# A change to a kernel

A Trainium2 kernel in raw Bass. Each change is traced through the code before it is run; then its result is given, and at the end why.

## The inputs

From the reference program:

~~~python
kernel_name = 'mk_gnn_resnorm_d4_gnn_r64_5759e9'
~~~

The reference program's inputs, by name, type and shape:

~~~text
x: float32 [100000, 32]
src: int32 [25000]
dst: int32 [25000]
edge_attr3_2x32: float32 [25000, 2, 32]
edge_attr_3: float32 [25000, 3]
edge_attr_32: float32 [25000, 32]
edge_weight: float32 [25000]
L0_gnn_w1: float32 [1, 64]
L0_gnn_b1: float32 [64]
L0_gnn_w2: float32 [64, 384]
L0_gnn_b2: float32 [384]
L2_gnn_W1: float32 [96, 64]
L2_gnn_b1: float32 [64]
L2_gnn_W2: float32 [64, 32]
L2_gnn_b2: float32 [32]
L3_gnn_W1: float32 [32, 32]
L3_gnn_b1: float32 [32]
L3_gnn_W2s: float32 [32, 64]
L3_gnn_b2s: float32 [64]
L3_gnn_W2d: float32 [32, 64]
L3_gnn_b2d: float32 [64]
L3_gnn_attn: float32 [1, 2, 32]
~~~

## The kernel

This version passes the check below. Parts that the changes do not touch are left out, as marked.

~~~python
from contextlib import ExitStack
from functools import partial
from math import pi, sqrt
import concourse.bass as bass
from concourse import mybir
N_NODES, FEAT = 100000, 32
N_EDGES = 25000
P = 128
T = -(-N_EDGES // P)
E_PAD = P * T
FULL = N_EDGES // T
EVEN = FULL // 16 * 16
# ... lines 13 to 15 left out
HI = -(-(N_NODES >> LOG_LO) // 16) * 16
# ... lines 17 to 26 left out
ENDS = 8
# ... lines 28 to 31 left out
FIRST_OUT = [12, 24]
TOP = -(-T // 8) * 8
SLOTS = 2
# ... lines 35 to 37 left out
GATHER_CHUNK = 28
CHUNKS = T // GATHER_CHUNK
SHORT_AFTER = 5
HIST_UNITS = GATHER_CHUNK // 2
HIST_SLOTS = HIST_UNITS // 2
QUADS = T // 4
EARLY = CHUNKS - 1
# ... lines 45 to 51 stand in the diff
D_CHUNKS = N_NODES // (P * D_ROWS)
D_TAIL = N_NODES - D_CHUNKS * P * D_ROWS
TAIL_P, TAIL_ROWS = D_TAIL // 4, 4
# ... lines 55 to 57 left out
D_UNITS = D_ROWS // UNIT_ROWS
# ... lines 59 to 69 left out
def gnn_kernel(nc, x, src, dst, r_feat, rel, edge_attr, edge_weight, w1, b1, w2, b2,
               m_w1, m_b1, m_w2, m_b2, g_w1, g_b1, g_w2s, g_b2s, g_w2d, g_b2d, attn, out):
    f32, i32, f16 = mybir.dt.float32, mybir.dt.int32, mybir.dt.float16
    ALU, ACT, AX = mybir.AluOpType, mybir.ActivationFunctionType, mybir.AxisListType.X
    with ExitStack() as ctx:
# ... lines 75 to 86 left out
        A_dst = sb("A_dst", [P, T, FEAT])
# ... lines 88 to 91 left out
        def edge_rows(words, width):
            return words[:, 0:T * width].rearrange("p (t f) -> p t f", f=width)
        msg_words = sb("A_msg", [P, T * (FEAT + 1) + 4])
        tmp_words = sb("A_tmp", [P, T * (FEAT + 1)])
        A_msg, msg_wide = edge_rows(msg_words, FEAT), edge_rows(msg_words, FEAT + 1)
# ... lines 97 to 142 left out
        idx_next = sb("idx_next", [P, T], i32)
# ... lines 144 to 186 left out
        src_rows = [sem(f"src_rows_{c}") for c in range(CHUNKS)]
        dst_rows = [sem(f"dst_rows_{c}") for c in range(CHUNKS)]
# ... lines 189 to 204 left out
        table_ready, table_stored = sem("table_ready"), sem("table_stored")
# ... lines 206 to 211 left out
        first_hop_ready, first_hop_out = sem("first_hop_ready"), sem("first_hop_out")
        sums2_in = [sem(f"sums2_in_{c}") for c in range(CHUNKS)]
        short_in = sem("short_in")
        acc_ready = sem("acc_ready")
        sums_in = [sem(f"sums_in_{c}") for c in range(CHUNKS)]
# ... lines 217 to 233 left out
        f_centered, f_squared, f_var, f_std = sem("f_centered"), sem("f_squared"), sem("f_var"), sem("f_std")
# ... lines 235 to 265 left out
        kept, run, before, run_end, spare = cv(P, T), cv(P, T), cv(P, T), cv(P, T), cv(P, TOP)
# ... lines 267 to 301 left out
        edge_no = small2[:, 0, :].bitcast(i32)
# ... lines 303 to 311 left out
        def bcast(ap, n):
            return ap.unsqueeze(len(ap.shape)).to_broadcast(list(ap.shape) + [n])
# ... lines 314 to 317 left out
        def pipeline(eng, *steps, after={}, loop=False, head=0):
            lag = len(steps) - 1
            def turn(i, parity):
                for k, step in enumerate(steps):
                    if step is None or isinstance(i, int) and not 0 <= i - k < QUADS:
# ... lines 323 to 325 left out
            while i < QUADS + lag:
                end = min([t for t in after if t >= i] + [QUADS - 1]) + 1
                pairs = (end - i) // 2
                if loop and i > lag + head and i % 2 == 0 and pairs > 1:
# ... lines 330 to 333 left out
                else:
                    turn(i, i % 2)
                    i += 1
# ... lines 337 to 349 stand in the diff
        def maxima_until(c):
            return weights_until(c) + ENDS if c >= 0 else 0
        assert maxima_until(EARLY - 1) < T
        HOOKS = dict(soft_max=12, exp_scores=13, weights=13, exp_rows=14, normalise=15, turn=16, take_turned=17, product=18,
                     take_product=19, sums=20, add=21, square=22, variance=23, root=24, scale=25)
        def in_time(hooks):
            after, late = {}, []
            last = QUADS + SLOTS - 1
            timed = [(CHUNK_QUADS * c + HOOKS[name], partial(part, c)) for name, part, chunks in hooks for c in chunks]
            for t, step in sorted(timed, key=lambda hook: hook[0]):
                if t <= last:
                    after.setdefault(t, []).append(step)
# ... lines 362 to 371 stand in the diff
                for step, lag, times in steps:
# ... lines 373 to 378 stand in the diff
                body(0, 0, 0, P, D_ROWS)
                body(1, 0, 1, P, D_ROWS)
                first = 1
            if last > first:
                with eng.Fori(first, last) as i:
                    body(i * 2, i, 0, P, D_ROWS)
                    body(i * 2 + 1, i, 1, P, D_ROWS)
            if tail:
                body(D_CHUNKS - 1, D_CHUNKS // 2, 0, P, D_ROWS)
                body(D_CHUNKS, D_CHUNKS // 2, 1, TAIL_P, TAIL_ROWS)
        def node_rows(ap, c, parts):
            if parts == P:
                return ap[bass.ds(c * (P * D_ROWS), P * D_ROWS), :].rearrange("(p r) f -> p r f", p=P)
            return ap[D_CHUNKS * P * D_ROWS:N_NODES, :].rearrange("(p r) f -> p r f", p=parts)
        def node_units(slot, n_rows):
            if n_rows == TAIL_ROWS:
                return [(0, slot, TAIL_ROWS)]
# ... lines 396 to 398 left out
        def _(sp):
# ... lines 400 to 417 left out
            sp.dma_start(wide[:, 0:T * FEAT], flat(A_dst[:])).then_inc(zeros_stored, 16)
            sp.dma_start(wide[:, T * FEAT:], A_dst[:, 0:T // FEAT + 1, :].rearrange("p t f -> p (t f)")[:, 0:T]).then_inc(zeros_stored, 16)
            for zeroed in (edge_sums, edge_sums2, tables[2]):
                sp.dma_start(zeroed.rearrange(main3, t=T), A_dst[:]).then_inc(zeros_stored, 16)
# ... lines 422 to 437 left out
            def x_parts(c):
                return (P, D_ROWS) if c < D_CHUNKS else (TAIL_P, TAIL_ROWS)
            def load_x(c):
                parts, n_rows = x_parts(c)
                if c >= X_SLOTS:
                    sp.wait_ge(x_copied, c - X_SLOTS + 1)
                sp.dma_start(x_in[0:parts, c % X_SLOTS, 0:n_rows, :], node_rows(x, c, parts)).then_inc(x_loaded[c % X_SLOTS], 16)
            def store_x(c):
                parts, n_rows = x_parts(c)
                sp.wait_ge(x_copied, c + 1)
                sp.dma_start(node_rows(x_pos, c, parts), x_out[0:parts, c % XP_SLOTS, 0:n_rows, :]
# ... lines 449 to 458 left out
            full_rows = D_CHUNKS * P * D_ROWS
            sp.dma_start(node_pos[:, 0:D_CHUNKS * D_ROWS].rearrange("p (c r) -> p c r", r=D_ROWS),
                         pos_table[0:full_rows, :].rearrange("(c p r) a -> p c (r a)", p=P, r=D_ROWS)).then_inc(node_pos_in, 16)
            sp.dma_start(node_pos[0:TAIL_P, D_CHUNKS * D_ROWS:D_CHUNKS * D_ROWS + TAIL_ROWS],
                         pos_table[full_rows:N_NODES, :].rearrange("(p r) a -> p (r a)", r=TAIL_ROWS)).then_inc(node_pos_in, 16)
            for c in range(D_CHUNKS + 1):
                store_x(c)
                if c + X_SLOTS <= D_CHUNKS:
# ... lines 467 to 473 stand in the diff
                sp.dma_start(n_x[0:parts, slot, 0:n_rows, :], node_rows(x, c, parts)).then_inc(n_loaded[slot], 16)
            sp.wait_ge(short_ready, 1)
            n = sp.value_load(n_short[0:1, 0:1], min_val=0, max_val=T)
            sp.wait_ge(gather_ok, 2)
            node_chunks(sp, load_nodes, 0, 1, False)
            exchange(0, tmp_wide)
            ahead = [1] + [last + 1 for _, last, _ in NODE_PAIRS[:2]] + [D_CHUNKS // 2]
            node_chunks(sp, load_nodes, ahead[0], ahead[1], False)
            sp.wait_ge(table_ready, parts_until(1))
# ... lines 483 to 487 left out
            node_chunks(sp, load_nodes, ahead[1], ahead[2], False)
            sp.wait_ge(table_ready, parts_until(2))
            with sp.If(n2 > FEW2):
                sp.dma_start(tables[2].rearrange(main3, t=T), A_msg).then_inc(table_stored, 16)
            with sp.Else():
                sp.dma_start(tables[2].rearrange(main3, t=T)[:, 0:FEW2, :], A_msg[:, FEW:FEW + FEW2, :]).then_inc(table_stored, 16)
            node_chunks(sp, load_nodes, ahead[2], ahead[3], True)
# ... lines 495 to 497 left out
            for c in range(CHUNKS):
                sp.dma_start(chunk(A_msg, c), chunk(edge_sums.rearrange(main3, t=T), c)).then_inc(sums_in[c], 16)
            sp.wait_ge(hop_done, 16 * FEWEST2 * 3)
            sp.wait_ge(short_in, 5)
            for c in range(CHUNKS):
                sp.dma_start(chunk(A_tmp, c), chunk(edge_sums2.rearrange(main3, t=T), c)).then_inc(sums2_in[c], 16)
            exchange(3, A_dst)
            for a, b in PIECES:
# ... lines 506 to 512 stand in the diff
                for a, b in PIECES:
                    sp.dma_start(rf[a:b, slot], edges[a * T:b * T, :].rearrange("(p t) f -> p t f", t=T)
# ... lines 515 to 518 left out
            assert REST % 4 == 0 and true_quads % 2 == 1 and QUADS % 2 == 1
# ... lines 520 to 524 left out
            for i in range((true_quads + 1) // 2, QUADS // 2):
                for slot in range(SLOTS):
                    load_rf(i * 2 + slot, slot, 0)
            load_rf(QUADS - 1, 0, 0)
            sp.wait_ge(scattered, 16 * T)
        @block.gpsimd
        def _(pool):
# ... lines 532 to 552 left out
            pool.affine_select(out=ident[:], in_=ident[:], compare_op=ALU.not_equal, fill=1.0, base=0,
# ... lines 554 to 597 left out
            for k in range(XP_SLOTS):
                pool.wait_ge(x_stored[k], 16 * len(range(k, D_CHUNKS + 1, XP_SLOTS)))
# ... lines 600 to 645 left out
            pool.wait_ge(table_stored, 16 * parts_until(0))
            pool.wait_ge(gather_ok, 2)
            short_columns(take_short(lambda t: msg_wide[:, t, :], tables[0], idx_short), few_done, range(FEWEST),
                          keep=lambda t: max(t - 24, 0) // 15)
            first_out = put_short(edge_sums, out_short, lambda t: A_sum[:, t, :])
            pool.wait_ge(first_hop_ready, 1)
            short_columns(first_out, first_hop_out, range(FIRST_OUT[0]))
            pool.wait_ge(table_stored, 16 * parts_until(1))
# ... lines 654 to 659 stand in the diff
            second_columns(take_short(lambda t: A_msg[:, t, :], tables[2], idx2))
            short_columns(first_out, first_hop_out, range(FIRST_OUT[1], FEWEST))
            pool.wait_ge(acc_ready, 1)
            second_columns(put_short(edge_sums2, out2, lambda t: A_tmp[:, t, :]))
            for k in (3, 4):
                pool.wait_ge(table_stored, 16 * parts_until(k))
                pool.wait_ge(gather_ok, k + 2)
                for q in range(QUADS):
# ... lines 668 to 676 left out
                    first = 4 * (quad_of(q) if k == 3 else q)
                    gather(lambda t: A_src[:, t, :], tables[k], pos_i, edge_limit, lambda t: here,
                           range(first, first + 4))
            for slot in range(SLOTS):
                pool.wait_ge(n_stored[slot], 16 * (D_CHUNKS // 2 + 1))
            for i, c in enumerate(LAST_ORDER):
                pool.wait_ge(final_ready, i + 1)
                for t in range(c * GATHER_CHUNK, (c + 1) * GATHER_CHUNK):
                    pool.indirect_dma_start(
                        out=out, out_offset=bass.IndirectOffsetOnAxis(ap=out_i[:, t:t + 1], axis=0),
                        in_=A_dst[:, t, :], in_offset=None, bounds_check=node_limit,
                        oob_is_err=False).then_inc(scattered, 16)
        @block.scalar
        def _(act):
            done = {"root": 0, "square": 0, "norm": 0}
            def next_root(scale, bias=None):
                done["root"] += 1
                act.wait_ge(var_ready, done["root"])
# ... lines 695 to 702 stand in the diff
                def take_root(i):
                    act.wait_ge(f_var, base + i + 1)
                    nc.scalar.activation(chunk(std, order[i]), chunk(stat, order[i]), ACT.Sqrt, scale=scale,
                                         bias=bias[:]).then_inc(f_std, 1)
                return square, take_root
            def norm(of, scale=1.0 / FEAT, bias=eps_t):
                in_turn(*norm_steps(of, scale=scale, bias=bias))
            def next_square(of):
                done["square"] += 1
                act.wait_ge(centered, done["square"])
# ... lines 713 to 715 left out
            for i in range(T // GATHER_CHUNK):
                for k in range(HIST_UNITS):
# ... lines 718 to 723 left out
                    nc.scalar.activation(lo_hot[:, 2 * slot + 1, :], far, ACT.Relu, scale=-1.0,
                                         bias=ones[:, 0:1]).then_inc(lo_ready, 1)
            def copy_x(c):
                parts, n_rows = (P, D_ROWS) if c < D_CHUNKS else (TAIL_P, TAIL_ROWS)
                to = x_out[0:parts, c % XP_SLOTS, 0:n_rows, :]
# ... lines 729 to 734 left out
                nc.scalar.copy(to[:, :, FEAT], node_pos[0:parts, c * D_ROWS:c * D_ROWS + n_rows])
                nc.scalar.copy(to[:, :, 0:FEAT], x_in[0:parts, c % X_SLOTS, 0:n_rows, :]).then_inc(x_copied, 1)
# ... lines 737 to 758 left out
            for u in range(T // 2):
# ... lines 760 to 763 left out
                nc.scalar.activation(hidT[:, u % PAIRS_DEEP, :], ew_all[:, q % EW_SLOTS, slot * 2 * P:(slot + 1) * 2 * P], ACT.Relu,
                                     bias=b1col[:], scale=w1col[:]).then_inc(hid_ready, 1)
# ... lines 766 to 770 left out
            norm(A_dst, ONE_VAR / FEAT, one_eps)
            act.wait_ge(gather_ok, 2)
            nc.scalar.copy(msg_wide[:, FEW:T, 0:FEAT], same[:, 0:1].unsqueeze(2).to_broadcast([P, T - FEW, FEAT])).then_inc(msg_cleared, 1)
# ... lines 774 to 776 left out
            def unit_sizes(c, j):
                return c % SLOTS, P if c < D_CHUNKS else TAIL_P, c * D_UNITS + j
            def bring_rows(c, j, s, nr):
                slot, parts, u = unit_sizes(c, j)
                width = (nr // 4) * parts
                act.wait_ge(n_turned, u + (1 + SLOTS * D_UNITS))
                act.wait_ge(n_mm, u + 1)
                nc.scalar.copy(n_xT[:, s, 0:width], banks[s][:, 0:width]).then_inc(n_xt, 1)
            def take_products(i, c, j, s, nr):
                slot, parts, u = unit_sizes(c, j)
                n, r = nr * FEAT, j * UNIT_ROWS
                act.wait_ge(n_mm, u + (1 + SLOTS))
                nc.scalar.activation(n_q[0:parts, slot, r:r + nr, :].rearrange("p r f -> p (r f)"),
                                     node_products(i, 0)[0:parts, 0:n], ACT.Square)
                if j == 0 and c >= SLOTS:
                    act.wait_ge(n_stored[slot], c // SLOTS * 16)
                nc.scalar.copy(n_o[0:parts, slot, r:r + nr, :].rearrange("p r f -> p (r f)"),
                               node_products(i, 1)[0:parts, 0:n]).then_inc(n_bank, 1)
            def node_norms(c):
                slot = c % SLOTS
                parts, n_rows = (P, D_ROWS) if c < D_CHUNKS else (TAIL_P, TAIL_ROWS)
                var, dev = n_s[0:parts, 4 * slot, 0:n_rows], n_s[0:parts, 4 * slot + 1, 0:n_rows]
                def node_root(k, scale, eps):
                    act.wait_ge(n_var, c * 2 + k)
                    nc.scalar.activation(dev, var, ACT.Sqrt, scale=scale, bias=eps[0:parts]).then_inc(n_std, 1)
                def node_square(half):
                    rows = slice(half * (n_rows // 2), (half + 1) * (n_rows // 2))
                    act.wait_ge(n_z, 2 * c + half + 1)
                    nc.scalar.activation(n_q[0:parts, slot, rows, :], n_o[0:parts, slot, rows, :],
                                         ACT.Square).then_inc(n_zsq, 1)
                def node_store():
                    node_root(2, 1.0 / FEAT, eps_t)
                    act.wait_ge(n_out, c + 1)
# ... lines 810 to 817 stand in the diff
                for i in range(len(units) + NODE_LAG):
                    if i < len(units):
                        bring_rows(*units[i])
                    if norms:
                        norms.pop(0)()
                    k = i - NODE_LAG
                    if k >= 0:
                        take_products(k, *units[k])
                        if k + 1 == len(units) or units[k + 1][0] != units[k][0]:
# ... lines 827 to 836 stand in the diff
            norm(A_dst)
            for slot in range(SLOTS):
                act.wait_ge(n_stored[slot], 16 * (D_CHUNKS // 2 + 1))
# ... lines 840 to 844 left out
                nc.scalar.copy(catT[:, slot, :], banks[slot][0:96, :]).then_inc(e_catT, 1)
            def hidden(q, slot):
                act.wait_ge(e_h, q + (1 + SLOTS))
# ... lines 848 to 866 stand in the diff
            act.wait_ge(table_stored, 16 * parts_until(4))
            def copy_turned3(q, slot):
                act.wait_ge(a_turned, q + (1 + SLOTS))
                act.wait_ge(a_mm, q + 1)
                nc.scalar.copy(catT3[:, slot, :], banks[slot][0:HF + 1, :]).then_inc(a_catT, 1)
            def slope(q, slot):
                act.wait_ge(a_mm, q + (1 + SLOTS))
                act.wait_ge(a_used, q + 1)
                nc.scalar.activation(leaky[:, slot], banks[2 + slot][:].rearrange("p (t g) -> p t g", t=4)
                                     [:, :, HF:2 * HF], ACT.Copy, scale=NEG_SLOPE).then_inc(a_act, 1)
                act.wait_ge(res_mm, q + (1 + SLOTS))
                nc.scalar.copy(A_dst[:, bass.ds(q * 4, 4), :], banks[4 + slot][:, 0:P].rearrange("p (t f) -> p t f", f=FEAT)
# ... lines 879 to 882 left out
            def exp_scores(c):
                act.wait_ge(exp_req, c + 1)
                at = slice(weights_until(c - 1), weights_until(c))
                nc.scalar.activation(pair_c[:, at, :], pair_c[:, at, :], ACT.Exp).then_inc(exp_done, 1)
            def exp_last_scores():
                act.wait_ge(exp_req, EARLY + 1)
                nc.scalar.activation(pair_c[:, 0:ENDS, :], pair_c[:, 0:ENDS, :], ACT.Exp)
                at = slice(weights_until(EARLY - 1), T)
# ... lines 891 to 894 left out
            def take_turned(width, n):
                act.wait_ge(msg_turned, n)
                if width > 512:
                    nc.scalar.copy(msgT[:, 512:width], banks[7][:, 0:width - 512])
                width = min(width, 512)
                nc.scalar.copy(msgT[:, 0:width], banks[6][:, 0:width]).then_inc(msg_T, 1)
            def take_product(columns, n):
                act.wait_ge(msg_mm, n)
                to = A_msg[:, columns, :].rearrange("p t f -> p (t f)")
                width = min(to.shape[1], 512)
                if to.shape[1] > 512:
                    nc.scalar.copy(to[:, 512:], banks[7][:, 0:to.shape[1] - 512])
                nc.scalar.copy(to[:, 0:width], banks[6][:, 0:width]).then_inc(msg_out, 1)
            def take_sums(c):
                act.wait_ge(msg_mm, c + 1)
                if c == 0:
                    act.wait_ge(run_ready, 1)
# ... lines 912 to 918 stand in the diff
            def columns_of(c):
                return slice(c * GATHER_CHUNK, (c + 1) * GATHER_CHUNK)
            first, early = slice(0, ENDS), range(EARLY)
            square, take_root = norm_steps(A_dst, A_msg, LAST_ORDER)
            n_long_reg = act.value_load(n_long[0:1, 0:1], min_val=0, max_val=E_PAD)
            with act.If(n_long_reg > ENDS):
# ... lines 925 to 939 left out
                in_turn(square, take_root)
            with act.Else():
                after, late = in_time([
# ... lines 943 to 945 left out
                    ("square", lambda c: square(c - 1), early[1:]), ("root", lambda c: take_root(c - 1), early[1:])])
                pipeline(act, None, copy_turned3, slope, after=after)
                for part in late:
                    part()
# ... lines 950 to 955 left out
                take_product(first, EARLY + 2)
                for i in (CHUNKS - 2, CHUNKS - 1):
                    square(i)
                    take_root(i)
# ... lines 960 to 962 left out
        def _(pe):
# ... lines 964 to 966 left out
            def seam(width):
                seams["n"] += 1
                pe.wait_ge(ends_ready, 3 + seams["n"])
                turn(banks[6][0:width, 0:P], end_col[:, 0:width], P).then_inc(ends_turned, 1)
                pe.wait_ge(carry_ready, seams["n"])
                turn(banks[7][:, 0:width], seam_shift[0:width, :], width).then_inc(carry_turned, 1)
            pe.wait_ge(consts_ready, 1)
            half = HI // 2
# ... lines 975 to 996 left out
            for h in range(2):
                of = node_count[:, h * half:(h + 1) * half]
                nc.tensor.matmul(banks[2 + h][:, 0:half], upto, of, start=True, stop=True)
                last = nc.tensor.matmul(banks[4 + h][:, 0:half], all_ones, of, start=True, stop=True)
# ... lines 1001 to 1031 left out
            turn(banks[6][0:1, 0:P], spare[:, 0:1], P).then_inc(count_turned, 1)
            for i in range(SHORT_AFTER * GATHER_CHUNK // 4, QUADS):
                radial_pair(i)
# ... lines 1035 to 1042 stand in the diff
                    slot, parts = c % SLOTS, P if c < D_CHUNKS else TAIL_P
                    if j == 0:
                        pe.wait_ge(n_loaded[slot], c // SLOTS * 16 + 16)
                    pe.wait_ge(n_xt, c * D_UNITS + (j + 1))
                    for k in range(nr // 4):
                        r = j * UNIT_ROWS + 4 * k
                        last = turn(banks[s][:, k * parts:(k + 1) * parts],
                                    n_x[0:parts, slot, r:r + 4, :].rearrange("p r f -> p (r f)"), parts)
                    last.then_inc(n_turned, 1)
                def products(i, c, j, s, nr):
                    parts, u = P if c < D_CHUNKS else TAIL_P, c * D_UNITS + j
                    pe.wait_ge(n_xt, u + (1 + SLOTS))
                    pe.wait_ge(n_bank, u + 1)
                    for k in range(nr // 4):
                        for w in range(2):
                            last = nc.tensor.matmul(node_products(i, w)[0:parts, k * P:(k + 1) * P],
                                                    n_xT[:, s, k * parts:(k + 1) * parts],
                                                    nodes_w[:, w * P:(w + 1) * P], start=True, stop=True)
                    last.then_inc(n_mm, 1)
                turn_rows(*units[0])
                for i, unit in enumerate(units):
                    if i + 1 < len(units):
                        turn_rows(*units[i + 1])
# ... lines 1066 to 1076 stand in the diff
            pe.sem_inc(e_turned, SLOTS)
            pe.sem_inc(e_h, SLOTS)
            pe.sem_inc(e_v, SLOTS)
# ... lines 1080 to 1097 left out
            pipeline(pe, turn_cat, first_product, second_product, after={SEAM_TURN: [lambda: seam(32)]})
# ... lines 1099 to 1138 left out
            after, late = in_time([("turn", lambda c: turn_messages(c * GATHER_CHUNK, CHUNK_QUADS, c + 1), early),
                                   ("product", lambda c: message_product(CHUNK_QUADS, c + 1), early)])
            pipeline(pe, turn_cat3, project, after=after)
            for part in [*after.get(QUADS + 1, ()), *late]:
                part()
# ... lines 1144 to 1155 left out
        def _(v):
            ends_reg = []
            count = {"norm": 0, "seq": 0, "root": 0, "square": 0, "ends": 0, "turned": 0, "carry": 0}
            def step(ins):
                count["seq"] += 1
                ins.then_inc(dve_seq, 1)
                v.wait_ge(dve_seq, count["seq"])
            def done(ins, s, n):
                ins.then_inc(s, 1)
                v.wait_ge(s, n)
            def tt(o, a, b, op):
                return v.tensor_tensor(out=o, in0=a, in1=b, op=op)
# ... lines 1168 to 1175 left out
            def root(ins):
                count["root"] += 1
                done(ins, var_ready, count["root"])
# ... lines 1179 to 1186 stand in the diff
                        make(c).then_inc(f_centered, 1)
                        return
                    step(make(c))
                    step(total(chunk(stat, c), chunk(a, c)))
                    step(ts(chunk(stat, c), chunk(stat, c), -1.0 / FEAT, ALU.mult))
                    tt(chunk(a, c), chunk(a, c), bcast(chunk(stat, c), FEAT), ALU.add).then_inc(f_centered, 1)
                def variance(i):
                    c = order[i]
                    v.wait_ge(f_squared, base + i + 1)
                    total(chunk(stat, c), chunk(squares, c)).then_inc(f_var, 1)
                def scale(i):
                    c = order[i]
                    v.wait_ge(f_std, base + i + 1)
                    step(v.reciprocal(chunk(std, c), chunk(std, c)))
                    finish(c, tt(chunk(a, c), chunk(a, c), bcast(chunk(std, c), FEAT), ALU.mult))
                return center, variance, scale
            def norm(a, make, finish, centered=False):
                in_turn(*norm_steps(a, make, finish, centered=centered))
            def seam(to, width, state_row, carry_row, mask, op0, op1, first, back=False, columns=None):
                e = 0 if back else to.shape[1] - 1
                count["ends"] += 1
                done(v.tensor_copy(end_col[:, 0:width], to[:, e, :]), ends_ready, count["ends"])
                v.wait_ge(ends_turned, count["ends"])
                w = slice(0, width)
                flip = slice(None, None, -1) if back else slice(None)
                step(v.tensor_tensor_scan(out=seam_state[w, flip], data0=rows[w, state_row, flip],
                                          data1=banks[6][w, 0:P][:, flip], initial=first, op0=op0, op1=op1))
                edge = P - 1 if back else 0
                step(v.memset(seam_shift[w, edge:edge + 1], first))
# ... lines 1216 to 1223 left out
                def add_carry(at):
                    for f in range(width):
# ... lines 1226 to 1259 left out
            v.memset(A_dst[:], 0.0).then_inc(gather_ok, 1)
# ... lines 1261 to 1481 left out
            for c in range(CHUNKS):
# ... lines 1483 to 1487 left out
                def n_rows(k):
# ... lines 1489 to 1526 left out
                v.tensor_copy(A_msg[:, cols, 0:8], path_sums[:, :, 0:8])
                step(tt(a4, n_first, bcast(path_sums[:, :, 8:16], 3), ALU.mult))
                step(tt(A_msg[:, cols, 8:32], path_sums[:, :, 16:40], vec_a, ALU.add))
                if c == SHORT_AFTER - 1:
                    make_short()
            sums(A_sum, A_msg)
            v.memset(msg_wide[:, 0:FEW, 0:FEAT], 0.0)
            step(v.memset(msg_wide[:, :, FEAT].bitcast(i32), SKIP))
            v.sem_inc(gather_ok, 1)
            v.wait_ge(pos_stored, 32)
            def first_table(c, ins):
                step(ins)
                v.tensor_copy(chunk(tmp_wide, c)[:, :, FEAT].bitcast(i32), chunk(short_row_i, c))
                tt(chunk(tmp_wide, c)[:, :, 0:FEAT], chunk(A_dst, c), bcast(chunk(dinv, c), FEAT), ALU.mult
                   ).then_inc(table_ready, 1)
            def add_layer0(c):
                v.wait_ge(dst_rows[c], 16 * GATHER_CHUNK)
                return tt(chunk(A_dst, c), chunk(A_dst, c), chunk(A_sum, c), ALU.add)
            norm(A_dst, add_layer0, first_table)
# ... lines 1546 to 1552 stand in the diff
                o, q = n_o[0:parts, slot, 0:n_rows, :], n_q[0:parts, slot, 0:n_rows, :]
                var, dev, r = s(0), s(1), s(2)
                def nroot(k, ins):
                    done(ins, n_var, c * 2 + k)
                    v.wait_ge(n_std, c * 2 + k)
                    nstep(v.reciprocal(r, dev))
                n_in = [0]
                def nstep(ins):
                    n_in[0] += 1
                    ins.then_inc(node_seq, 1)
                    v.wait_ge(node_seq, c * NODE_STEPS + n_in[0])
                halves = [slice(half * (n_rows // 2), (half + 1) * (n_rows // 2)) for half in range(2)]
                v.wait_ge(n_bank, c * D_UNITS + (n_unit + NODE_DEEP))
                nroot(1, total(var, q))
                nstep(tt(o, o, bcast(r, FEAT), ALU.mult))
                for rows in halves:
                    tt(o[:, rows, :], o[:, rows, :], mid(gb1c[0:parts], n_rows // 2), ALU.add).then_inc(n_z, 1)
                v.wait_ge(n_zsq, 2 * c + 1)
                total(var[:, halves[0]], q[:, halves[0], :])
                v.wait_ge(n_zsq, 2 * c + 2)
# ... lines 1573 to 1585 stand in the diff
                step(total(end_col[0:1, 1:2], banks[6][0:1, 0:P], ALU.max))
                v.sem_inc(seam_taken, 1)
            def second_list():
                step(v.tensor_copy(idx_f, idx_next[:, 0:FEW]))
# ... lines 1590 to 1606 left out
                ts(tmp_wide[:, 0:FEW, FEAT].bitcast(i32), row2, float(SKIP), ALU.add)
                take_count()
                for r in range(FEW2 // 8):
                    at = slice(8 * r, 8 * r + 8)
# ... lines 1611 to 1618 left out
                few = slice(0, FEW2)
# ... lines 1620 to 1638 left out
            def use_short_list():
# ... lines 1640 to 1645 left out
                ts(tmp_wide[:, :, FEAT].bitcast(i32), std[:], row_base[:], ALU.add, -1.0, ALU.add)
                step(v.memset(msg_wide[:], 0.0))
                v.memset(msg_wide[:, :, FEAT].bitcast(i32), SKIP).then_inc(gather_ok, 1)
                done(v.tensor_copy(stat[:], dinv2[:]), table_ready, parts_until(1))
            def use_second_list():
                few = slice(0, FEW2)
                v.tensor_copy(dinv2[:, few], std[:, few])
                v.tensor_copy(idx2[:, few], idx2_new)
                step(v.memset(msg_wide[:, few, :], 0.0))
                v.memset(msg_wide[:, few, FEAT].bitcast(i32), SKIP).then_inc(gather_ok, 1)
                done(v.tensor_copy(stat[:, few], dinv2[:, few]), table_ready, parts_until(1))
            def second_hop(width, to_table):
                acc, by = A_tmp[:, 0:width, :], bcast(dinv2[:, 0:width], FEAT)
                v.tensor_copy(idx2[:, 0:width], msg_wide[:, 0:width, FEAT].bitcast(i32))
                step(scan(acc, msg_wide[:, 0:width, 0:FEAT], same2, ALU.mult, ALU.add, 0.0))
                if width == FEW2:
                    v.memset(A_msg[:, 0:width, :], 0.0).then_inc(gather_ok, 1)
                seam(acc, FEAT, 0, 1, in_first2, ALU.mult, ALU.add, 0.0)
                v.sem_inc(seam_taken, 1)
                step(tt(acc, acc, by, ALU.mult))
                done(tt(to_table, acc, by, ALU.mult), table_ready, parts_until(2))
                if width == T:
                    v.wait_ge(table_stored, 16 * parts_until(2))
                    v.memset(A_msg[:, 0:width, :], 0.0).then_inc(gather_ok, 1)
            def third_hop(width):
                acc, msg, by = A_tmp[:, 0:width, :], A_msg[:, 0:width, :], bcast(dinv2[:, 0:width], FEAT)
                step(scan(msg, msg, same2, ALU.mult, ALU.add, 0.0))
                seam(msg, FEAT, 0, 1, in_first2, ALU.mult, ALU.add, 0.0)
# ... lines 1674 to 1680 stand in the diff
            before_it = dict(count)
            seq_after = count["seq"] + 100
            with v.If(n > FEW):
# ... lines 1684 to 1706 left out
            with v.Else():
                use_second_list()
                v.sem_inc(dve_seq, seq_after - count["seq"])
# ... lines 1710 to 1716 stand in the diff
                with v.If(n2 > FEW2):
                    hop(T)
# ... lines 1719 to 1725 stand in the diff
            v.wait_ge(first_hop_out, 16 * FEWEST)
            v.wait_ge(short_in, 4)
            tt(A_src[:], A_src[:], bcast(stat[:], FEAT), ALU.add).then_inc(centered, 1)
            for c in range(CHUNKS):
                v.wait_ge(sums_in[c], 16)
                last = stt(chunk(A_dst, c), chunk(A_msg, c), 0.25, chunk(A_dst, c), ALU.mult, ALU.add)
            step(last)
            v.wait_ge(squared, count["square"])
# ... lines 1734 to 1744 left out
            v.wait_ge(centered, count["square"])
            step(v.reciprocal(r3[:], std[:]))
            v.sem_inc(gather_ok, 1)
            def add_layer1(c):
                v.wait_ge(sums2_in[c], 16)
                return stt(chunk(A_dst, c), chunk(A_tmp, c), 0.25, chunk(A_dst, c), ALU.mult, ALU.add)
            norm(A_dst, add_layer1, lambda c, ins: ins.then_inc(table_ready, 1), centered=True)
            v.wait_ge(table_ready, parts_until(3))
            spread(A_sum, A_dst, A_msg)
            v.wait_ge(ea_in, 48)
            for slot in range(SLOTS):
                v.wait_ge(n_stored[slot], 16 * (D_CHUNKS // 2 + 1))
# ... lines 1757 to 1767 left out
            def take(turn, slot):
                q = quad_of(turn)
                starts = isinstance(turn, int) and turn in (0, END_QUADS)
# ... lines 1771 to 1783 left out
            def join_ends():
                last = slice(T - ENDS, T)
# ... lines 1786 to 1791 left out
                v.sem_inc(carry_ready, 1)
            v.wait_ge(table_stored, 16 * parts_until(3))
            def add_layer2(c):
# ... lines 1795 to 1801 stand in the diff
            with v.If(ends_reg[0] > ENDS):
                def pass_early():
                    pass_seam()
                    v.wait_ge(carry_turned, count["carry"])
# ... lines 1806 to 1812 stand in the diff
                after = {SEAM_TURN: [lambda: seam(*maxima_seam, columns=slice(0, ENDS))]}
                for c in range(CHUNKS - 1):
# ... lines 1815 to 1824 stand in the diff
            v.sem_inc(gather_ok, 1)
            v.wait_ge(table_ready, parts_until(4))
            spread(A_sum, A_dst, A_msg, count["carry"])
# ... lines 1828 to 1849 left out
            def forward(to, of, mask, lo, hi, op0, op1, first):
                for h in range(HEADS):
                    so_far = to[:, lo - 1, h:h + 1] if lo else first
# ... lines 1853 to 1864 left out
            def weigh(rows, by):
                tt(heads(rows), heads(rows), bcast(by, FEAT), ALU.mult).then_inc(w_ready, 1)
            def normalise(rows, columns, sums_to, n):
# ... lines 1868 to 1871 left out
                tt(A_msg[:, columns, :], rows[:, :, 0:FEAT], rows[:, :, FEAT:HF], ALU.add).then_inc(msg_ready, 1)
# ... lines 1873 to 1917 left out
            def last_weights():
                first_last = weights_until(EARLY - 1)
                v.wait_ge(a_used, QUADS + SLOTS)
# ... lines 1921 to 1938 left out
            first, early, by_chunk = slice(0, ENDS), range(EARLY), []
            center, variance, scale = norm_steps(
                A_dst, lambda c: tt(chunk(A_dst, c), chunk(A_dst, c), sums_rows if c in by_chunk else chunk(A_sum, c), ALU.add),
                lambda c, ins: ins.then_inc(final_ready, 1), A_msg, LAST_ORDER, centered=True)
# ... lines 1943 to 1945 left out
            with v.If(long_reg > ENDS):
                v.sem_inc(msg_ready, EARLY)
                pipeline(v, bring_both, None, score)
                v.wait_ge(a_used, QUADS + SLOTS)
# ... lines 1950 to 1980 left out
            with v.Else():
                after, late = in_time([
# ... lines 1983 to 2022 left out
~~~

## The check

Each version is built for the chip and then run in the instruction-level simulator with its race detector on. The run must end, and the outputs must be finite and agree with the reference within bounds. A version can fail by a data race, a semaphore race, a deadlock, NaN or inf, wrong values, a read of memory that it has not written, or a refusal by the build. The simulator fills memory that was never written with NaN and refuses most reads of bytes that still belong to an earlier tile.

## Change 1, to the kernel above

~~~diff
--- before.py
+++ after.py
@@ -45,7 +45,7 @@
 WINDOW = GATHER_CHUNK + 2 * ENDS
 CHUNK_QUADS = GATHER_CHUNK // 4
 MSG = GATHER_CHUNK * FEAT
-TABLE_PARTS = [CHUNKS, 1, 1, CHUNKS, CHUNKS]
+TABLE_PARTS = [CHUNKS, 1, 1, CHUNKS, CHUNKS + 1]
 def parts_until(k):
     return sum(TABLE_PARTS[:k + 1])
 D_ROWS = 60
@@ -337,13 +337,15 @@
                 for step in after.get(i - 1, ()):
                     step()
         def chunk(a, c):
-            return a[:, c * GATHER_CHUNK:(c + 1) * GATHER_CHUNK]
+            return a[:, c] if isinstance(c, slice) else a[:, c * GATHER_CHUNK:(c + 1) * GATHER_CHUNK]
         END_QUADS = ENDS // 4
         SEAM_TURN = 2 * END_QUADS + 2
         def quad_of(turn):
             if isinstance(turn, int) and turn < END_QUADS:
                 return QUADS - END_QUADS + turn
             return turn - END_QUADS
+        LAST_PIECE = T - ENDS - 4
+        LAST_PIECES = [*range(CHUNKS - 1), slice((CHUNKS - 1) * GATHER_CHUNK, LAST_PIECE), slice(LAST_PIECE, T)]
         LAST_ORDER = [*range(1, CHUNKS), 0]
         def weights_until(c):
             return (c + 1) * GATHER_CHUNK + ENDS if c >= 0 else 0
@@ -362,10 +364,10 @@
                 else:
                     late.append(step)
             return after, late
-        def in_turn(*steps):
-            for i in range(CHUNKS + len(steps) - 1):
+        def in_turn(*steps, parts=CHUNKS):
+            for i in range(parts + len(steps) - 1):
                 for k, step in enumerate(steps):
-                    if 0 <= i - k < CHUNKS:
+                    if 0 <= i - k < parts:
                         step(i - k)
         def staggered(*steps):
             for i in range(max(lag + times for _, lag, times in steps)):
@@ -373,6 +375,7 @@
                     if 0 <= i - lag < times:
                         step(i - lag)
         NODE_PAIRS = [(0, 3, False), (3, 4, False), (4, 5, False), (5, D_CHUNKS // 2, True)]
+        NODE_CHUNKS = [range(0, 5), range(5, 8), range(8, 10), range(10, D_CHUNKS + 1)]
         assert D_CHUNKS % 2 == 1 and D_UNITS % 2 == 1
         def node_chunks(eng, body, first, last, tail):
             if first == 0:
@@ -467,7 +470,7 @@
                     load_x(c + X_SLOTS)
             def exchange(k, of, order=range(CHUNKS)):
                 for i, c in enumerate(order):
-                    sp.wait_ge(table_ready, parts_until(k) - CHUNKS + i + 1)
+                    sp.wait_ge(table_ready, parts_until(k) - TABLE_PARTS[k] + i + 1)
                     sp.dma_start(chunk(tables[k].rearrange(main3, t=T), c), chunk(of, c)).then_inc(table_stored, 16)
             def load_nodes(c, half, slot, parts, n_rows):
                 sp.wait_ge(n_turned, c * D_UNITS + D_UNITS)
@@ -506,7 +509,7 @@
                 sp.dma_start(A_tmp[a:b], edge_attr[a * T:b * T, :].rearrange(main3, t=T)).then_inc(ea_in, 16)
             sp.dma_start(A_tmp[FULL:FULL + 1, 0:REST, :],
                          edge_attr[FULL * T:N_EDGES, :].rearrange("(p t) f -> p t f", p=1)).then_inc(ea_in, 16)
-            exchange(4, A_dst)
+            exchange(4, A_dst, LAST_PIECES)
             edges = r_feat.rearrange("e h f -> e (h f)")
             def load_rf(q, slot, rest_row):
                 sp.wait_ge(a_used, q + 1)
@@ -654,6 +657,7 @@
             pool.wait_ge(gather_ok, 3)
             n2 = pool.value_load(n_short2[0:1, 0:1], min_val=0, max_val=T)
             second_columns(take_short(lambda t: msg_wide[:, t, :], tables[1], idx2))
+            pool.wait_ge(first_hop_ready, 2)
             short_columns(first_out, first_hop_out, range(*FIRST_OUT))
             pool.wait_ge(table_stored, 16 * parts_until(2))
             pool.wait_ge(gather_ok, 4)
@@ -695,8 +699,8 @@
                 nc.scalar.activation(std[:], stat[:], ACT.Sqrt, scale=scale,
                                      bias=bias[:] if bias else 0.0).then_inc(std_ready, 1)
             def norm_steps(of, squares=A_sum, order=range(CHUNKS), scale=1.0 / FEAT, bias=eps_t):
-                base = done["norm"] * CHUNKS
-                done["norm"] += 1
+                base = done["norm"]
+                done["norm"] += len(order)
                 def square(i):
                     act.wait_ge(f_centered, base + i + 1)
                     nc.scalar.activation(chunk(squares, order[i]), chunk(of, order[i]), ACT.Square).then_inc(f_squared, 1)
@@ -810,8 +814,7 @@
                     act.dma_start(node_rows(out, c, parts), n_o[0:parts, slot, 0:n_rows, :]).then_inc(n_stored[slot], 16)
                 return [lambda: node_root(1, THREE_VAR / FEAT, three_eps), lambda: node_square(0), lambda: node_square(1),
                         node_store]
-            def nodes(first, last_pair, tail):
-                chunks = list(range(2 * first, 2 * last_pair)) + ([D_CHUNKS - 1, D_CHUNKS] if tail else [])
+            def nodes(chunks):
                 units = [(c, *unit) for c in chunks
                          for unit in node_units(c % SLOTS, D_ROWS if c < D_CHUNKS else TAIL_ROWS)]
                 norms = []
@@ -827,10 +830,10 @@
                             norms += node_norms(units[k][0])
                 for part in norms:
                     part()
-            nodes(*NODE_PAIRS[0])
+            nodes(NODE_CHUNKS[0])
             next_root(1.0)
-            for window in NODE_PAIRS[1:]:
-                nodes(*window)
+            for chunks in NODE_CHUNKS[1:]:
+                nodes(chunks)
             next_square(A_src)
             next_root(TWO_VAR / FEAT, two_eps)
             next_root(THREE_VAR / FEAT, three_eps)
@@ -848,19 +851,20 @@
                 act.wait_ge(e_v, q + 1)
                 nc.scalar.activation(hidT2[0:HID0, slot, :], banks[2 + slot][0:HID0, :], ACT.Relu,
                                      bias=mb1[:]).then_inc(e_hT, 1)
-            square, take_root = norm_steps(A_dst, A_msg)
+            square, take_root = norm_steps(A_dst, A_msg, LAST_PIECES)
             n_ends_reg = act.value_load(n_ends[0:1, 0:1], min_val=0, max_val=T)
             with act.If(n_ends_reg > ENDS):
                 pipeline(act, None, copy_turned, hidden, loop=True)
-                in_turn(square, take_root)
+                in_turn(square, take_root, parts=len(LAST_PIECES))
             with act.Else():
                 after = {}
                 for c in range(CHUNKS - 1):
                     after[7 * c + 12] = [lambda c=c: square(c)]
                     after[7 * c + 14] = [lambda c=c: take_root(c)]
                 pipeline(act, None, copy_turned, hidden, after=after)
-                square(CHUNKS - 1)
-                take_root(CHUNKS - 1)
+                for i in (CHUNKS - 1, CHUNKS):
+                    square(i)
+                    take_root(i)
             act.sem_inc(a_catT, SLOTS)
             act.sem_inc(a_act, SLOTS)
             act.sem_inc(res_used, SLOTS)
@@ -912,7 +916,7 @@
                 elif c == 1:
                     act.wait_ge(first_sums, 1)
                 else:
-                    act.wait_ge(f_centered, CHUNKS * (done["norm"] - 1) + c - 1)
+                    act.wait_ge(f_centered, done["norm"] - CHUNKS + c - 1)
                 nc.scalar.copy(run_same[:, :, 1:], mid(same[:, columns_of(c)], FEAT))
                 nc.scalar.copy(sums_rows[:, 16:], banks[7][:, 0:MSG - 512].rearrange("p (t f) -> p t f", f=FEAT))
                 nc.scalar.copy(sums_rows[:, 0:16], banks[6][:].rearrange("p (t f) -> p t f", f=FEAT)).then_inc(msg_out, 1)
@@ -1035,8 +1039,7 @@
             seam(32)
             pe.sem_inc(n_mm, SLOTS)
             pe.sem_inc(n_turned, SLOTS * D_UNITS)
-            def nodes(window, first, last_pair, tail):
-                chunks = list(range(2 * first, 2 * last_pair)) + ([D_CHUNKS - 1, D_CHUNKS] if tail else [])
+            def nodes(window, chunks):
                 units = [(c, *unit) for c in chunks
                          for unit in node_units(c % SLOTS, D_ROWS if c < D_CHUNKS else TAIL_ROWS)]
                 def turn_rows(c, j, s, nr):
@@ -1066,11 +1069,11 @@
                     if i == NODE_DEEP - 1 and window:
                         pe.wait_ge(seam_taken, window)
                     products(i, *unit)
-            for window, (first, last_pair, tail) in enumerate(NODE_PAIRS):
-                nodes(window, first, last_pair, tail)
-                if not tail:
+            for window, chunks in enumerate(NODE_CHUNKS):
+                nodes(window, chunks)
+                if window + 1 < len(NODE_CHUNKS):
                     seam(32)
-                if first == 0:
+                if window == 0:
                     pe.wait_ge(count_ready, 2)
                     turn(banks[6][0:1, 0:P], end_col[:, 0:1], P).then_inc(count_turned, 1)
             seam(32)
@@ -1179,8 +1182,8 @@
                 v.wait_ge(std_ready, count["root"])
                 step(v.reciprocal(std[:], std[:]))
             def norm_steps(a, make, finish, squares=A_sum, order=range(CHUNKS), centered=False):
-                base = count["norm"] * CHUNKS
-                count["norm"] += 1
+                base = count["norm"]
+                count["norm"] += len(order)
                 def center(i):
                     c = order[i]
                     if centered:
@@ -1546,7 +1549,9 @@
             v.wait_ge(table_ready, parts_until(0))
             root(ts(stat[:], dinv_short[:], 1.0, ALU.mult))
             step(v.tensor_copy(dinv_short[:], std[:]))
-            def nodes(c, half, slot, parts, n_rows):
+            def node_chunk(c):
+                slot = c % SLOTS
+                parts, n_rows = (P, D_ROWS) if c < D_CHUNKS else (TAIL_P, TAIL_ROWS)
                 n_unit = len(node_units(slot, n_rows))
                 def s(k):
                     return n_s[0:parts, 4 * slot + k, 0:n_rows]
@@ -1573,13 +1578,18 @@
                 nroot(2, total(var[:, halves[1]], q[:, halves[1], :]))
                 assert n_in[0] == NODE_STEPS
                 done(tt(o, o, bcast(r, FEAT), ALU.mult), n_out, c + 1)
+            def nodes(chunks):
+                for c in chunks:
+                    node_chunk(c)
             n = v.value_load(n_short[0:1, 0:1], min_val=0, max_val=T)
             def first_hop(width):
                 a_sum, by = A_sum[:, 0:width, :], bcast(dinv_short[:, 0:width], FEAT)
-                v.tensor_copy(idx_next[:], msg_wide[:, :, FEAT].bitcast(i32))
                 step(scan(a_sum, msg_wide[:, 0:width, 0:FEAT], same_short, ALU.mult, ALU.add, 0.0))
                 seam(a_sum, FEAT, 0, 1, in_first_short, ALU.mult, ALU.add, 0.0)
-                done(tt(a_sum, a_sum, by, ALU.mult), first_hop_ready, 1)
+                head, rest = slice(0, FIRST_OUT[0]), slice(FIRST_OUT[0], width)
+                done(tt(a_sum[:, head, :], a_sum[:, head, :], by[:, head, :], ALU.mult), first_hop_ready, 1)
+                step(v.tensor_copy(idx_next[:], msg_wide[:, :, FEAT].bitcast(i32)))
+                done(tt(a_sum[:, rest, :], a_sum[:, rest, :], by[:, rest, :], ALU.mult), first_hop_ready, 2)
                 tt(tmp_wide[:, 0:width, 0:FEAT], a_sum, by, ALU.mult)
             def take_count():
                 v.wait_ge(count_turned, 2)
@@ -1674,7 +1684,7 @@
                 v.sem_inc(seam_taken, 1)
                 step(tt(msg, msg, by, ALU.mult))
                 done(tt(acc, acc, msg, ALU.add), acc_ready, 1)
-            node_chunks(v, nodes, *NODE_PAIRS[0])
+            nodes(NODE_CHUNKS[0])
             v.wait_ge(few_done, 16 * FEWEST)
             v.wait_ge(short_in, 1)
             v.wait_ge(msg_cleared, 1)
@@ -1710,7 +1720,7 @@
             count["seq"] = seq_after
             for k, hop in ((1, lambda width: second_hop(width, A_msg[:] if width == T else A_msg[:, FEW:FEW + FEW2, :])),
                            (2, third_hop)):
-                node_chunks(v, nodes, *NODE_PAIRS[k])
+                nodes(NODE_CHUNKS[k])
                 v.wait_ge(hop_done, 16 * FEWEST2 * k)
                 v.wait_ge(short_in, k + 1)
                 before_it = dict(count)
@@ -1719,7 +1729,7 @@
                 count.update(before_it)
                 with v.Else():
                     hop(FEW2)
-            node_chunks(v, nodes, *NODE_PAIRS[3])
+            nodes(NODE_CHUNKS[3])
             step(total(stat[:], A_src[:]))
             step(ts(stat[:], stat[:], -1.0 / FEAT, ALU.mult))
             count["square"] += 1
@@ -1795,7 +1805,7 @@
                 step(tt(chunk(A_msg, c), chunk(A_sum, c), chunk(A_dst, c), ALU.max))
                 return tt(chunk(A_dst, c), chunk(A_dst, c), chunk(A_msg, c), ALU.add)
             center, variance, scale = norm_steps(A_dst, add_layer2, lambda c, ins: ins.then_inc(table_ready, 1),
-                                                 A_msg)
+                                                 A_msg, LAST_PIECES)
             maxima_seam = (A_sum, FEAT, 2, 3, in_first_pen, ALU.add, ALU.max, -BIG)
             before_it = dict(count)
             seq_after = count["seq"] + 64
@@ -1806,7 +1816,7 @@
                 pipeline(v, bring_rows, None, None, take, after={SEAM_TURN: [pass_early]}, loop=True, head=END_QUADS)
                 join_ends()
                 seam(*maxima_seam, columns=slice(0, T))
-                in_turn(center, variance, scale)
+                in_turn(center, variance, scale, parts=len(LAST_PIECES))
                 v.sem_inc(dve_seq, seq_after - count["seq"])
             count.update(before_it)
             with v.Else():
@@ -1815,10 +1825,12 @@
                     after[7 * c + 11] = [lambda c=c: center(c)]
                     after[7 * c + 13] = [lambda c=c: variance(c)]
                     after[7 * c + 14] = [lambda c=c: scale(c)]
+                after[QUADS] = [lambda: center(CHUNKS - 1)]
+                after[QUADS + 1] = [lambda: variance(CHUNKS - 1), lambda: scale(CHUNKS - 1)]
                 pipeline(v, bring_rows, None, None, take, after=after)
                 join_ends()
                 for part in (center, variance, scale):
-                    part(CHUNKS - 1)
+                    part(CHUNKS)
                 pass_seam()
                 v.sem_inc(dve_seq, seq_after - count["seq"])
             count["seq"] = seq_after
~~~

### Trace

1. Hunks in order.
 - `TABLE_PARTS[4]` becomes CHUNKS+1, which shifts `parts_until(4)` for `table_ready` and `table_stored`.
 - `chunk` takes a slice; `LAST_PIECE` and `LAST_PIECES` are new.
 - `in_turn` takes `parts`. `NODE_CHUNKS` is new.
 - `exchange` uses `TABLE_PARTS[k]`, and exchange 4 runs over LAST_PIECES.
 - Pool gains `wait_ge(first_hop_ready, 2)`.
 - `norm_steps` on act and v bases its counts on the sum of `len(order)`.
 - act, pe and v `nodes` take chunk lists; sp `load_nodes` keeps NODE_PAIRS.
 - `take_sums` uses `done["norm"] - CHUNKS`.
 - `first_hop` splits its scaling in two and moves the `idx_next` copy between.
 - Layer 2's norm runs in 8 pieces, with hooks at QUADS and QUADS+1.

2. Constants. T = ceil(25000/128) = 196, CHUNKS = 7, QUADS = 49, ENDS = 8, CHUNK_QUADS = 7. LAST_PIECE = 196-8-4 = 184. LAST_PIECES = 0..5, slice(168,184), slice(184,196): 8 entries covering every column once. TABLE_PARTS = [7,1,1,7,8]; parts_until = 7, 8, 9, 16, 24. D_ROWS = 60: a chunk is 7680 rows, D_CHUNKS = 13, tail 160 rows, TAIL_P = 40. D_CHUNKS//2 = 6.

3. NODE_CHUNKS against NODE_PAIRS. Old windows held chunks 0-5, 6-7, 8-9 and 10-13. New windows hold 0-4, 5-7, 8-9 and 10-13, still 14 chunks in ascending order. Only chunk 5 moves, from before the first seam to after it. act, pe and v all use the new lists.

4. Does chunk 5 moving past the seam deadlock against sp? `ahead = [1] + [last + 1 for _, last, _ in NODE_PAIRS[:2]] + [6]` gives [1, 4, 5, 6]. sp loads chunks 0,1; then exchange 0; then chunks 2 to 7, because `node_chunks(eng, body, 1, 4)` covers pairs 1-3; then waits `table_ready >= parts_until(1)`. `load_nodes` waits `sp.wait_ge(n_turned, c * D_UNITS + D_UNITS)`, with pe pre-adding SLOTS*D_UNITS. So loading chunk c needs (c+1)*D_UNITS - 2*D_UNITS units, which means chunk c-2 turned. Chunk 7 therefore needs chunk 5 turned.

5. When is chunk 5 turned? In pe's window 1, after window 0's seam(32). That seam waits `ends_ready`, raised by v's `seam` in `first_hop`, then `carry_ready`. sp, at chunk 7, waits until pe starts window 1. Previously chunk 7 needed chunk 5 of window 0, so sp could go on before the first hop. Now sp stands at chunk 7 while v runs the first hop. What does v's first hop need from sp? `v.wait_ge(few_done, 16 * FEWEST)` comes from pool, which waits `table_stored >= 16*parts_until(0)` from exchange 0, issued earlier. `short_in` is waited on too; its issuer is in left-out lines. pe's window 1 begins after seam and count turn, both served by v. So chunk 5 gets turned without sp beyond loads 0-6. Then chunk 7 loads, and sp reaches `table_ready >= 8`, which v raised in the short-list block.

6. Does v wait on something that sp gives after that, before pe can turn chunk 5? pe's window 0 code ends `if window == 0: pe.wait_ge(count_ready, 2)`, then turns banks[6], and v's `take_count` waits `count_turned`, 2. Then v does `done(... table_ready, parts_until(1))`, its own increment. `use_short_list` has left-out lines; what shows waits on nothing of sp. v then runs NODE_CHUNKS[1], chunk 5 first: it needs `n_bank`, from act's `take_products`.

7. act order. `nodes(NODE_CHUNKS[0])`, then `next_root(1.0)`, then window 1. `next_root` waits `var_ready`; the matching v `root(...)` for the dinv of the second list stands in left-out lines of the second_list region, as before, after v's window 0 and seam. act holds chunk 5 until then, and v meets it only afterwards. act's DMA queue stores from `node_store`, whose waits are per chunk. The order agrees on all three engines.

8. pe's seam_taken guard: `if i == NODE_DEEP - 1 and window: pe.wait_ge(seam_taken, window)`. Window 1 waits for 1, given by `v.sem_inc(seam_taken, 1)` after `take_count` in the printed tail. The bank choice `node_products(i, w)` depends on i inside a window; act uses i from 0 in its own window too. act's `products` index k restarts with the same list, so both sides agree. Does the odd split of 5 and 3 chunks upset anything by parity? Slots derive from c % SLOTS, and the unit s comes from `node_units(c % SLOTS, ...)`. NODE_LAG, NODE_DEEP and the unit list are left out; D_UNITS is asserted odd. The bank s is probably (slot+j)%2, which alternates across chunks for odd D_UNITS, so a window starting at odd chunk 5 begins with the other s. pe's `turn_rows` waits `n_xt >= u + 1`, which with initial increments guards bank reuse by global u, not by i.

9. Products banks are guarded by `pe.wait_ge(n_bank, u + 1)`, with v waiting `n_unit + NODE_DEEP`, so n_bank is pre-added NODE_DEEP and a product waits for unit u-NODE_DEEP globally. At a window's start the i restarts at 0, so the bank of product 0 may have been last used by a unit less than NODE_DEEP back. Window 0 used to hold 6*D_UNITS units, now 5*D_UNITS. Is that safe? At a window boundary pe passes the seam, whose `ends_ready` comes from v after v's `nodes` finished that window, hence after act's `take_products` of all its units. So every product bank is drained before the seam. This closes at `done(v.tensor_copy(end_col[:, 0:width], to[:, e, :]), ends_ready, ...)`, reached only after `nodes(NODE_CHUNKS[0])`.

10. The seam uses banks[6] and banks[7]; products before `seam_taken` are limited to NODE_DEEP-1 indices, unaffected.

11. v's `node_chunk` computes parts and slot itself with plain ints: c=13 gives slot 1, TAIL_P 40, 4 rows, equal to the tail call. `n_in` waits `node_seq >= c * NODE_STEPS + n_in`, ascending. Formerly registers drove the loops, so more instructions are unrolled; no limit is printed. v.nodes of window 1 is outside If blocks, so counts stay consistent.

12. first_hop. Old: `idx_next` copy unsynced, then step(scan). New: scan, seam, head multiply with `first_hop_ready` 1, idx copy with step, rest multiply to 2, then `tt(tmp_wide...)`. FIRST_OUT = [12, 24], head = 0:12, and `range(FIRST_OUT[0])` scatters columns 0-11 after value 1. Later `range(12,24)` follows `pool.wait_ge(first_hop_ready, 2)`. Values: `done` waits 1 then 2, both from v only. Widths T and FEW both must exceed 24; FEW holds at least FEWEST, whose columns pool scatters. `by[:, head, :]` slices a broadcast AP, a 3-D view [P,width,FEAT] with zero last step, legal.

13. Does anything overwrite msg_wide's FEAT column before the idx_next copy moved later? The writers are v's earlier memset, pool's gathers from tables[0] (drained by few_done and short_in), and v's own memsets in `use_short_list` and `use_second_list`, later in order. pool's next gather into msg_wide waits `gather_ok >= 3`, raised there. act's copy writes only 0:FEAT and `msg_cleared` precedes. Readers of idx_next follow the step. sp's DMA reading tmp_wide is ordered by table_ready. The copy's int32 bits pass as before.

14. Could the pool wait for value 2 block? It stands after `second_columns(take_short(... tables[1], idx2))`, and v goes from value 1 to value 2 without pool's help. In the n > FEW branch, pool is served by its unseen path; first_hop is the same function for both widths.

15. Norm counts. v: norm layer0 gives base 0, layer1 base 7, layer2 base 14 with 8 pieces, last base 22. act: `norm(A_dst, ONE_VAR...)`, `norm(A_dst)`, LAST_PIECES base 14, last base 22 with LAST_ORDER of 7. `done["norm"]` is then 29, so `take_sums` waits 22 + c - 1, replacing 7*3 + c - 1 = 20 + c. These agree. act's calls of norm through `norm_steps(of, scale, bias)` use default order. `in_turn` with default parts 7 fits.

16. Layer 2, else branch. v: `after[QUADS] = center(6)`, at turn 49: slice(168,184). Then `after[50]` = variance(6), scale(6). Then join_ends and center, variance, scale of 7. The pipeline has steps bring_rows, None, None, take, so lag 3; it runs i to QUADS+3-1 = 51. Take of turn q happens at i = q+3, so after i=49 take has done turns up to 46, if hooks run after the turn's steps (`for step in after.get(i - 1, ())` with i already raised). quad_of(46) = 46-2 = 44, columns 176-179. Quad 45 is columns 180-183, turn 47, taken at i = 50. Center(6) reads A_sum columns 168:184, so quads 42 to 45, of which quad 45 is not yet there at i=49.

17. That needs testing against existing hooks: center(c) at 7c+11. c=0: columns 0-27, quads 0-6, turns 2-8, taken at i = 5..11. So i = 11 is exactly the take of turn 8: hook consistent with no slack. For slice to column 184, quad 45, turn 47, take at i = 50. The hook is at QUADS = 49. With the hook run after turn 49, quad 45's rows are not scored. Does add_layer2 need take's output? It reads `chunk(A_sum, c)` and `chunk(A_dst, c)`.

18. What take writes is left out, and `pipeline`'s step-to-turn rule is `0 <= i - k < QUADS`, so step k=3 runs turn i-3. The hook rule is visible: `turn(i, i % 2)`, `i += 1`, then `after.get(i - 1, ())`, so hooks of i run after the steps of i. Cross-check with the seam: SEAM_TURN = 6 adds carry to columns 0:8, quads 0 and 1, turns 2 and 3, taken at i = 5 and 6. That is again exactly in time. Chunk 5 gives 46: quad 41, turn 43, i = 46. All three passing hooks sit on the same bound, so the bound for column 183 is i = 50.

19. Follow it to the result. At hook 49, `step(tt(chunk(A_msg, c), chunk(A_sum, c), chunk(A_dst, c), ALU.max))` reads A_sum columns 180:184 before take(47) has run at i = 50. No wait can repair this, since both are on the Vector queue in program order. A_sum there still holds what `spread(A_sum, A_dst, A_msg)` wrote earlier: written and finite. So columns 180-183 take the maximum with a stale value, are normalised, and go on to tables[4] by exchange 4 and into the last layer. The body of `take` is left out; that it writes the maxima into A_sum rests on `maxima_seam` naming A_sum.

20. Is the else branch the one run? `with v.If(ends_reg[0] > ENDS)` selects the looped path only for long runs at the ends. With 25000 edges over 100000 nodes short runs are expected, so the else branch runs. The If branch calls `in_turn` after join_ends and would be right.

21. Deadlock at the new hooks? variance(6) at i = 50 waits `f_squared >= 21`, from act after its pipeline. act's last hidden(48) waits `e_v >= 49` with SLOTS pre-added, i.e. second_product(46), and `e_h >= 51`, first_product(48), fed by bring_rows(48) at i = 48. Neither visibly needs take(47) or take(48). act's i in (6, 7) order matches v's. pool and act wait `table_stored >= 16*24`; exchange 4 starts at table_ready 24-8+1 = 17 and issues 8.

22. Forecast: the windows, counts and first-hop split hold. The layer-2 piece to column 184 is centred one turn before quad 45's maxima are made, on every schedule. The values are finite, so the outputs of four of 196 columns are expected to differ from the reference. The remaining doubt is the unseen body of `take`.

Verdict before the run: it gives wrong values (chance of passing: 22 in 100).

### Result

The version deadlocked.

~~~text
DeadlockException: Deadlock detected!
simulate(): machine quiescent with 21 timeline(s) still parked — deadlock:
  core 0 I-14281: parked on SemWait { wait: SyncWait { sync_type: semaphore, id: 161, ant_name: Some("table_ready"), wait_mode: sem_ge_imm, wait_value: Some(24), wait_reg: None }, receive_overhead_ns: 7 }
  core 0 I-2464: parked on SemWait { wait: SyncWait { sync_type: semaphore, id: 162, ant_name: Some("table_stored"), wait_mode: sem_ge_imm, wait_value: Some(384), wait_reg: None }, receive_overhead_ns: 8 }
  core 0 I-319: parked on SemWait { wait: SyncWait { sync_type: semaphore, id: 161, ant_name: Some("table_ready"), wait_mode: sem_ge_imm, wait_value: Some(24), wait_reg: None }, receive_overhead_ns: 0 }
[cut]
~~~

## Trying a fix

I-14281 and I-319 both wait for `table_ready` at 24, and I-2464 waits for `table_stored` at 384, which is 16 * 24. `parts_until(4)` is 24: layer 2 owes eight increments after 16, one from each `scale`. In the else branch the loop sets `after[7 * c + 14]`; for c = 5 that key is 49, equal to `QUADS`. The new line `after[QUADS] = [lambda: center(CHUNKS - 1)]` replaces that list, so `scale(5)` never runs and the count ends at 23. The repair has to leave key 49 to `scale(5)`. Appending the centre there would keep the early read of steps 16 to 19: quad 45 is turn 47, taken at i = 50. Moving the centre to `QUADS + 1`, and variance and scale to `QUADS + 2`, cures both. The act hooks, last at 49, have no such collision.

~~~diff
--- before.py
+++ after.py
@@ -1826,6 +1826,6 @@
                     after[7 * c + 13] = [lambda c=c: variance(c)]
                     after[7 * c + 14] = [lambda c=c: scale(c)]
-                after[QUADS] = [lambda: center(CHUNKS - 1)]
-                after[QUADS + 1] = [lambda: variance(CHUNKS - 1), lambda: scale(CHUNKS - 1)]
+                after[QUADS + 1] = [lambda: center(CHUNKS - 1)]
+                after[QUADS + 2] = [lambda: variance(CHUNKS - 1), lambda: scale(CHUNKS - 1)]
                 pipeline(v, bring_rows, None, None, take, after=after)
                 join_ends()
~~~

All eight scales now run, so `table_ready` reaches 24 and exchange 4 can bring `table_stored` to 384. The vector pipeline has lag 3 and runs i up to 51, so hooks 50 and 51 both fire, and column 183 has been taken before the centre. The hook at 51 waits for the square and root that act issues after its own pipeline, which needs no later vector turn. Left-out bodies, and a fault in later code that the deadlock hid, remain the risk. Chance of passing: 85 in 100.

The patched version passed the check.

The run confirms that with key 49 left to `scale(5)` the deadlock is gone and the outputs agree; the patched version was not run on a chip. The patch cures the fault. It keeps all eight pieces, and the steps of piece 6 each move a turn later. No run tested the two moves apart, so the early read of steps 16 to 19, which rests on the left-out body of `take`, is not proven.

## Why change 1 failed

The rule comes from the code: `after` is a plain dict, and assigning a key again replaces its list without an error. Before the change this dict held the seam at `SEAM_TURN`, which is 6, and the loop's hooks at `7 * c + 11`, `7 * c + 13` and `7 * c + 14`. No two of these keys coincide, and the last piece ran after the pipeline, outside the dict.

A chip would stop as well (not run): the missing increment is in the program itself, and the Trainium skill's "Debugging Trainium Hangs" names unsatisfiable semaphore waits as a cause of hangs.

The trace in hindsight. Step 16 went wrong. It set down "`after[QUADS]` = center(6), at turn 49" and took the key to be free. Steps 17 and 18 computed only keys of the centering hooks, 11 and 46, and the seam's key 6, and not the third hook line at c = 5. Counting scale calls (0 to 4, 6 and 7) against the 24 of step 2 would have shown the gap.

Step 21 asked about deadlock but followed only the waits at the new hooks, never the number of `table_ready` increments. Its closing statement that exchange 4 issues 8 is false: SP issues seven pieces and parks. Step 22's statement that the counts hold fails for the same reason. Step 15 is right about the bases.

The early centering of steps 16 to 19 is a separate matter. Its effect on values was not run, since the deadlock stopped the run first, and the patched version centers at `QUADS + 1`. Step 20's choice of branch fits the result, since the other branch would issue all eight scales.

To carry over. When a change assigns a key in a dict of turn hooks that already has entries, compute every key it holds, those of each trip of a loop included, and look for a collision, then count the increments that are left against each wait on the total.
